# A change to a kernel

A Trainium2 kernel in raw Bass. Each change is traced through the code before it is run; then its result is given, and at the end why.

## The inputs

From the reference program:

~~~python
kernel_name = 'mk_adj_ffn_d1_adj_r2_8df035'
_drawn_inputs = setup_inputs
def setup_inputs(seed: int=0):
    np.random.seed(seed)
    _w = jnp.asarray
    def _rec_inputs():
        import jax
        import jax.numpy as jnp
        _gk = jax.random.key(seed)
        x = 4.136e-05 + 0.9999 * jax.random.normal(jax.random.fold_in(_gk, 1), (4096, 256), jnp.float32)
        _a = jax.random.bernoulli(jax.random.fold_in(_gk, 2), 0.000488281, (4096, 4096))
        _a = jnp.logical_or(_a, jnp.swapaxes(_a, -1, -2))
        _a = jnp.logical_or(_a, jnp.eye(4096, dtype=bool))
        _af = _a.astype(jnp.float32)
        adj = _af
        return (x, adj)
    x, adj = _rec_inputs()
    def _L0_gnn_setup():
        import jax, jax.numpy as jnp
        import numpy as np
        N = 8192
        D_IN = 256
        D_OUT = 256
        AVG_DEG = 32.0
        key = jax.random.key(seed)
        k1, k2, k3, k4 = jax.random.split(key, 4)
        p = AVG_DEG / N
        adjacency = (jax.random.uniform(k1, (N, N)) < p).astype(jnp.float32)
        adjacency = jnp.maximum(adjacency, adjacency.T)
        node_degree = jnp.sum(adjacency, axis=1, keepdims=True) + 1.0
        x = jax.random.normal(k2, (N, D_IN), dtype=jnp.float32)
        W = jax.random.normal(k3, (D_IN, D_OUT), dtype=jnp.float32) * (1.0 / np.sqrt(D_IN))
        b = jax.random.normal(k4, (D_OUT,), dtype=jnp.float32) * 0.01
        return {'x': x, 'adjacency': adjacency, 'node_degree': node_degree, 'W': W, 'b': b}
    _L0_gnn_all = _L0_gnn_setup()
    _L0_gnn_in = {k: v for k, v in _L0_gnn_all.items() if k in ('W', 'b')}
    del _L0_gnn_all
    def _L0_ffn_setup():
        import jax, jax.numpy as jnp
        import numpy as np
        IN_DIM = 256
        HID = 512
        E = 16
        TOPK = 2
        key = jax.random.key(seed)
        ks = jax.random.split(key, 8)
        s = 0.02
        x = jax.random.normal(ks[0], (4, 1024, IN_DIM), dtype=jnp.float32)
        Wr = jax.random.normal(ks[1], (IN_DIM, E), dtype=jnp.float32) * s
        br = jnp.zeros((E,), dtype=jnp.float32)
        W1 = jax.random.normal(ks[2], (E, IN_DIM, HID), dtype=jnp.float32) * s
        b1 = jnp.zeros((E, HID), dtype=jnp.float32)
        W2 = jax.random.normal(ks[3], (E, HID, IN_DIM), dtype=jnp.float32) * s
        b2 = jnp.zeros((E, IN_DIM), dtype=jnp.float32)
        return {'x': x, 'Wr': Wr, 'br': br, 'W1': W1, 'b1': b1, 'W2': W2, 'b2': b2}
    _L0_ffn_all = _L0_ffn_setup()
    _L0_ffn_in = {k: v for k, v in _L0_ffn_all.items() if k in ('Wr', 'br', 'W1', 'b1', 'W2', 'b2')}
    del _L0_ffn_all
    return {'x': x, 'adj': adj, 'L0_gnn_W': _L0_gnn_in['W'], 'L0_gnn_b': _L0_gnn_in['b'], 'L0_ffn_Wr': _L0_ffn_in['Wr'], 'L0_ffn_br': _L0_ffn_in['br'], 'L0_ffn_W1': _L0_ffn_in['W1'], 'L0_ffn_b1': _L0_ffn_in['b1'], 'L0_ffn_W2': _L0_ffn_in['W2'], 'L0_ffn_b2': _L0_ffn_in['b2']}
def setup_inputs(seed=0):
    import zlib
    import numpy as np
    out = dict(_drawn_inputs(seed))
    spreads = {'L0_ffn_br': (0.0, 0.287), 'L0_ffn_b1': (0.0, 0.8), 'L0_ffn_b2': (0.0, 0.272)}
    factors = {'L0_gnn_b': 8.0}
    for name, (base, spread) in spreads.items():
        noise = np.random.default_rng([zlib.crc32(name.encode()), seed]).standard_normal(out[name].shape)
        drawn = base * np.exp(spread * noise) if base else spread * noise
        out[name] = jnp.asarray(drawn.astype(out[name].dtype))
    for name, factor in factors.items():
        out[name] = (out[name] * factor).astype(out[name].dtype)
    return out
~~~

## The kernel

This version passes the check below. Parts that the changes do not touch are left out, as marked.

~~~python
from contextlib import ExitStack
import numpy as np
import concourse.bass as bass
from concourse import mybir
ALU = mybir.AluOpType
ACT = mybir.ActivationFunctionType
AX_X = mybir.AxisListType.X
F32 = mybir.dt.float32
F16 = mybir.dt.float16
I32 = mybir.dt.int32
U32 = mybir.dt.uint32
P = 128
N = 4096
D = 256
E = 16
H = 512
TOPK = 2
T = N // P
DC = D // P
HC = H // P
CH = 4
CW = N // CH
JC = CW // P
G = 2 * CH
XC = CH
XT = T // XC
HW = D + 2
EPS = 1e-5
CAP = N
BLOCKS = N * TOPK // P + E - 1
U = 8
ROUNDS = (BLOCKS + U - 1) // U
SPARE = ROUNDS * U - N * TOPK // P
PLACES = E * CAP + SPARE * P
LW = 16
SX = 2.0 ** 11
SW = 2.0 ** 8
SH = 2.0 ** 6
def build(nc, x, adj, gnn_W, gnn_b, Wr, br, W1, b1, W2, b2, out):
    ctx = ExitStack()
    def sb(name, shape, dt):
        return ctx.enter_context(nc.sbuf_tensor(name, shape, dt))
    def sem(name):
        return ctx.enter_context(nc.semaphore(name))
    feats = nc.dram_tensor("feats", (N + P, 2 * D), F32, kind="Internal").ap()
    lists = nc.dram_tensor("lists", (PLACES, LW), I32, kind="Internal").ap()
    results = nc.dram_tensor("results", (TOPK * N + P, D), F32, kind="Internal").ap()
    w1h = sb("w1h", [P, E * DC * H], F16)
    w1l = sb("w1l", [P, E * DC * H], F16)
    w2h = sb("w2h", [P, E * HC * D], F16)
# ... lines 51 to 70 stand in the diff
    wg = sb("wg", [P, DC, D], F32)
    gb = sb("gb", [P, D], F32)
# ... lines 73 to 78 stand in the diff
    ones16 = sb("ones16", [P, P], F16)
    iota_e = sb("iota_e", [P, E], F32)
    iota_p = sb("iota_p", [P, 1], F32)
    thr = sb("thr", [P, T], F32)
    mhalf = sb("mhalf", [P, XT], F32)
    zrow = hl[:, :, :].rearrange("p a b -> p (a b)").bitcast(F32)
    mean = sb("mean", [P, T], F32)
    rstd = sb("rstd", [P, T], F32)
# ... lines 87 to 92 stand in the diff
    eT = sb("eT", [P, D], F32)
    x1, xf = pooled, xs
    pay = sb("pay", [P, 2 * D], F16)
    base = sb("base", [P, 2, D], F32)
# ... lines 97 to 106 left out
    i8 = sb("i8", [P, 8], U32)
    sc = sb("sc", [P, 8], F32)
# ... lines 109 to 116 stand in the diff
    posf = sb("posf", [P, 2], F32)
    posi = sb("posi", [P, 2], I32)
    tok = sb("tok", [P, TOPK, 2], F32)
    tok_step = sb("tok_step", [P, TOPK, 2], F32)
    place = sb("place", [P, 2, LW], I32)
    cnt = sb("cnt", [P, E], F32)
# ... lines 123 to 137 stand in the diff
    q_o = banks[6:8]
    S = {}
    def ev(name):
        if name not in S:
            S[name] = sem(name)
        return S[name]
    def after(eng, name, t):
# ... lines 145 to 156 stand in the diff
    def landed4(eng, sems, q, r):
        eng.wait_ge(sems[r % 4], (q * (U // 4) + r // 4 + 1) * 16)
    def landed(eng, sems, q, r):
        eng.wait_ge(sems[r], (q + 1) * 16)
    FC = N // P // 4
    y_v = results[0:TOPK * N, :].rearrange("(p k j) d -> p k (j d)", p=P, k=FC)
    out_v = out.rearrange("(p k j) d -> p k (j d)", p=P, k=FC)
    ybuf = [w2h[:, :].bitcast(F32)[:, k * 8 * D:(k + 1) * 8 * D] for k in range(4)]
    obuf = [w2l[:, :].bitcast(F32)[:, k * 4 * D:(k + 1) * 4 * D] for k in range(4)]
    x_v = x.rearrange("(n p) d -> p n d", p=P)
    consts = [(wg[:, :, :], gnn_W.rearrange("(c p) n -> p c n", p=P)),
              (wr[:, :, :], Wr.rearrange("(c p) n -> p c n", p=P)),
              (b2s[:, :], b2),
              (gb[:, :], gnn_b.rearrange("(a d) -> a d", a=1).broadcast_to([P, D])),
              (brb[:, :], br.rearrange("(a d) -> a d", a=1).broadcast_to([P, E]))]
# ... lines 172 to 181 left out
    def is_(t, cond):
        return cond(t) if isinstance(t, int) else True
    def over_blocks(eng, step):
        for r in range(U):
            step(0, r)
# ... lines 187 to 193 stand in the diff
    def exists(q, r):
        return not isinstance(q, int) or 0 <= U * q + r < BLOCKS
    def blk(q, r):
        return q * U + r
# ... lines 198 to 261 stand in the diff
        with sp.Fori(1, ROUNDS - 1) as q:
            for r in range(U):
                load_list(q, r)
        for r in range(BLOCKS - U * (ROUNDS - 1)):
            load_list(ROUNDS - 1, r)
# ... lines 267 to 281 stand in the diff
    def _(pe):
        def transposes(t, c):
            pe.wait_ge(ev("cast"), t * CH + c + 1)
# ... lines 285 to 302 left out
        def logits(s):
            after(pe, "xf_T_copied", s)
            if is_(s, lambda s: s >= 1):
                after(pe, "run_counted", s - 1)
            for c in range(DC):
# ... lines 308 to 322 stand in the diff
            has_s = is_(s, lambda s: 0 <= s < T)
            has_r = is_(r, lambda r: 0 <= r < T)
            for g in range(G):
                c, half = divmod(g, 2)
                if has_t and not half:
# ... lines 328 to 330 left out
                        transposes(t2, c2)
# ... lines 332 to 338 stand in the diff
                        both = [lambda: pe.matmul(ps_acc[odd][:, 0:D + 1], w, xh[:, j, 0:D + 1],
# ... lines 340 to 351 left out
                if g == 3 and has_s:
# ... lines 353 to 360 stand in the diff
        transposes(0, 0)
        transposes(0, 1)
# ... lines 363 to 380 stand in the diff
                low = xgT[:, r % 2, D + c * P:D + (c + 1) * P]
# ... lines 382 to 387 left out
        def hidden_T(q, r):
            after(pe, "gelued", blk(q, r))
            if not isinstance(q, int) or blk(q, r) >= 2:
                after(pe, "low_cut", blk(q, r) - 2)
            for c in range(HC):
                mm = pe.transpose(q_g[r % 2][:, c * P:(c + 1) * P], hg[r % 2][:, c * P:(c + 1) * P], id32[:, :])
            mm.then_inc(ev("hidden_T"), 1)
        def expert_out(q, r):
            after(pe, "low_cut", blk(q, r))
# ... lines 397 to 426 stand in the diff
        def cast(t, c):
            landed(act, a_in, t, c)
            if is_(t, lambda t: t * CH + c >= 2):
                act.wait_ge(ev("transposed"), t * CH + c - 1)
            act.activation(a16[:, c % 2, :], abuf[:, c * CW:(c + 1) * CW], ACT.Copy).then_inc(ev("cast"), 1)
# ... lines 432 to 446 left out
        def high_part(s):
# ... lines 448 to 450 left out
            act.activation(pay[:, 0:D], xf[:, :], ACT.Copy).then_inc(ev("high_made"), 1)
        def exps(s):
# ... lines 453 to 473 stand in the diff
            has_r = is_(r, lambda r: 0 <= r < T)
            for g in range(G):
                if g == 0 and has_r:
                    copy_xf_T(r)
                if g % 2 == 0:
                    t2, c2 = step_up(t, g // 2, 3)
                    if is_(t2, lambda t2: t2 < T):
                        cast(t2, c2)
                if g == 1 and has_r:
                    exps(r)
# ... lines 484 to 494 stand in the diff
            step(i * 2, 0, i)
# ... lines 496 to 498 left out
        def gelu(q, r):
            after(act, "biased", blk(q, r))
            if not isinstance(q, int) or blk(q, r) >= 2:
                after(act, "hidden_T", blk(q, r) - 2)
            act.activation(hg[r % 2], hb[r % 2], ACT.Gelu).then_inc(ev("gelued"), 1)
        def cut_high(q, r):
            after(act, "hidden_T", blk(q, r))
            if not isinstance(q, int) or blk(q, r) >= 2:
                after(act, "expert_out", blk(q, r) - 2)
# ... lines 508 to 517 stand in the diff
        V = dve
        def tile_of(c):
            return (xin if c < 2 else xin2), (c % 2) * XT
        def stats(c):
# ... lines 522 to 529 left out
            V.tensor_tensor(mean[:, c * XT:(c + 1) * XT], m_e, m_o, ALU.add).then_inc(ev("mean_sum"), 1)
# ... lines 531 to 536 stand in the diff
            V.tensor_tensor(dif8[:, :], dif8[:, :], dif8[:, :], ALU.mult).then_inc(ev("dif2"), 1)
            after(V, "dif2", c)
            after(V, "var_sum", c)
            V.scalar_tensor_tensor(out=var8[:, c, :], in0=dif8[:, :], scalar=D / 4.0, in1=var8[:, c, :],
                                   op0=ALU.mult, op1=ALU.add).then_inc(ev("var_made"), 1)
            after(V, "var_made", c)
            V.tensor_scalar(var8[:, c, :], var8[:, c, :], 1.0 / D, EPS, ALU.mult, ALU.add)\
# ... lines 544 to 557 stand in the diff
            V.wait_ge(ev("transposed"), t * CH + c + 1)
# ... lines 559 to 571 stand in the diff
                after(V, "xf_T", s - 1)
# ... lines 573 to 601 left out
        def norm_x1(s, odd):
            after(V, "x1_rstd", s)
            V.tensor_scalar(xf[:, :], x1[:, :], mv[:, 0:1], vr[:, 1:2], ALU.subtract, ALU.mult)\
# ... lines 605 to 611 stand in the diff
            after(V, "logits", s)
            V.scalar_tensor_tensor(out=lg[:, :], in0=ps_S[:, 0:E], scalar=1.0 / SX, in1=brb[:, :],
                                   op0=ALU.mult, op1=ALU.add).then_inc(ev("lg_made"), 1)
# ... lines 615 to 618 left out
        def top2(s):
# ... lines 620 to 635 left out
            V.tensor_scalar(sc[:, 5:7], p8[:, 0:2], sc[:, 4:5], None, ALU.mult).then_inc(ev("top_w"), 1)
            after(V, "top_if", s)
            V.tensor_scalar(oh[:, 0, :], iota_e[:, :], i2[:, 0:1], None, ALU.is_equal).then_inc(ev("hot0"), 1)
            V.tensor_scalar(oh[:, 1, :], iota_e[:, :], i2[:, 1:2], None, ALU.is_equal).then_inc(ev("hot1"), 1)
# ... lines 640 to 650 stand in the diff
            after(V, "place_base", s)
            V.tensor_tensor(run[:, :], ps_S[:, 2 * E:3 * E], run[:, :], ALU.add).then_inc(ev("run_counted"), 1)
# ... lines 653 to 663 left out
            after(V, "place1", s)
# ... lines 665 to 675 stand in the diff
            s, r = t - 1, t - 2
            has_s = is_(s, lambda s: 0 <= s < T)
            has_r = is_(r, lambda r: 0 <= r < T)
            for g in range(G):
                if g % 2 == 0:
                    t2, c2 = step_up(t, g // 2, 1)
                    if is_(t2, lambda t2: t2 < T and (t2, c2) != (0, 1)):
                        copy_chunk(t2, c2)
                if g == 0 and has_s:
                    pool_x(s, 1 - odd)
                if g == 1 and has_r:
                    top1(r)
                if g == 2 and has_r:
                    top2(r)
                if g == 4 and has_s:
                    graph_add(s, 1 - odd)
                if g == 5 and has_r:
# ... lines 693 to 700 stand in the diff
                               op0=ALU.mult, op1=ALU.add).then_inc(ev("table_step"), 1)
        V.wait_ge(ev("table_step"), 1)
        V.wait_ge(ev("w_cut"), T)
        V.tensor_tensor(over, cnt[:, :].unsqueeze(2).broadcast_to([P, E, T]),
                        thr[:, :].unsqueeze(1).broadcast_to([P, E, T]), ALU.is_gt).then_inc(ev("table_step"), 1)
# ... lines 706 to 713 stand in the diff
        V.wait_ge(ev("table_step"), 5)
        V.tensor_scalar(cum[:, :], cum[:, :], iota_p[:, 0:1], None, ALU.is_le).then_inc(ev("table_step"), 1)
        V.wait_ge(ev("table_step"), 6)
        V.tensor_reduce(tbl[:, 0:1], cum[:, :], AX_X, ALU.add).then_inc(ev("table_step"), 1)
# ... lines 718 to 734 stand in the diff
            if not isinstance(q, int) or blk(q, r) >= 2:
# ... lines 736 to 742 stand in the diff
            V.scalar_tensor_tensor(out=hb[r % 2], in0=q_h[r % 2][:, :], scalar=1.0 / (SX * SW),
                                   in1=b1all[:, bass.ds(e * H, H)],
                                   op0=ALU.mult, op1=ALU.add).then_inc(ev("biased"), 1)
        def cut_low(q, r):
            after(V, "high_cut", blk(q, r))
            V.scalar_tensor_tensor(out=hl[:, r % 2, :], in0=q_g[r % 2][:, :], scalar=SH, in1=hh[:, r % 2, :],
                                   op0=ALU.mult, op1=ALU.subtract).then_inc(ev("low_cut"), 1)
        def weigh(q, r):
            after(V, "expert_out", blk(q, r))
# ... lines 752 to 770 stand in the diff
            if k >= 4:
# ... lines 772 to 776 left out
    def _(pool):
        L = pool
# ... lines 779 to 781 left out
        L.affine_select(out=id32[:, :], in_=id32[:, :], compare_op=ALU.not_equal, fill=1.0, base=0,
                        pattern=[[-1, P]], channel_multiplier=1).then_inc(ev("p_id32"), 1)
        L.wait_ge(ev("p_id32"), 2)
        L.tensor_copy(id16[:, :], id32[:, :]).then_inc(ev("constants"), 1)
        L.wait_ge(ev("p_ones16"), 1)
        L.affine_select(out=before[:, :], in_=ones16[:, :], compare_op=ALU.is_gt, fill=0.0, base=0,
                        pattern=[[1, P]], channel_multiplier=-1).then_inc(ev("constants"), 1)
# ... lines 789 to 798 left out
        L.iota(run[:, :], [[CAP, E]], base=0, channel_multiplier=0, allow_small_or_imprecise_dtypes=True)\
         .then_inc(ev("constants"), 1)
        L.iota(thr[:, :], [[P, T]], base=0, channel_multiplier=0, allow_small_or_imprecise_dtypes=True)\
# ... lines 802 to 837 stand in the diff
            n = DC * H
# ... lines 839 to 848 left out
        def list_tokens(s):
# ... lines 850 to 853 left out
            for k in range(TOPK):
                L.indirect_dma_start(lists, bass.IndirectOffsetOnAxis(ap=posi[:, k:k + 1].bitcast(U32), axis=0),
# ... lines 856 to 862 stand in the diff
                cut_weights(t, odd, e)
            if is_(s, lambda s: 0 <= s < T):
                rstd1(s)
            if is_(r, lambda r: 0 <= r < T):
                list_tokens(r)
            if is_(s, lambda s: 0 <= s < T):
                store_feats(s)
            if is_(r, lambda r: 0 <= r < T):
# ... lines 871 to 911 stand in the diff
_OUTS = [((N, D), 'float32')]
# ... lines 913 to 930 left out
~~~

## The check

Each version is built for the chip and then run in the instruction-level simulator with its race detector on. The run must end, and the outputs must be finite and agree with the reference within bounds. A version can fail by a data race, a semaphore race, a deadlock, NaN or inf, wrong values, a read of memory that it has not written, or a refusal by the build. The simulator fills memory that was never written with NaN and refuses most reads of bytes that still belong to an earlier tile.

## Change 1, to the kernel above

~~~diff
--- before.py
+++ after.py
@@ -51,20 +51,19 @@
     w2l = sb("w2l", [P, E * HC * D], F16)
     xin = w2h[:, :].bitcast(F32).rearrange("p (n d) -> p n d", d=D)
     xin2 = w2l[:, :].bitcast(F32).rearrange("p (n d) -> p n d", d=D)
-    pads = w1l[:, :].bitcast(I32).rearrange("p (q w) -> p q w", w=LW)
-    pads2 = w1h[:, 0:SPARE * LW * 2].bitcast(I32).rearrange("p (q w) -> p q w", w=LW)
+    pads = w1l[:, (E * DC * H - 2 * P * LW):].bitcast(I32).rearrange("p (q w) -> p q w", w=LW)
     xparts = sb("xparts", [P, T * (HW + D)], F16)
     xh = xparts[:, 0:T * HW].rearrange("p (n w) -> p n w", w=HW)
     xl = xparts[:, T * HW:T * (HW + D)].rearrange("p (n w) -> p n w", w=D)
     b1all = xparts[:, 0:2 * E * H].bitcast(F32)
     abuf = sb("abuf", [P, CH * CW], F32)
-    xg = [abuf[:, k * 2 * D:(k + 1) * 2 * D] for k in range(4)]
+    xg = [abuf[:, k * 2 * D:(k + 1) * 2 * D] for k in range(U)]
     xg16 = [g[:, 0:D].bitcast(F16) for g in xg]
-    hb = [abuf[:, 8 * D + k * H:8 * D + (k + 1) * H] for k in range(2)]
-    hg = [abuf[:, 12 * D + k * H:12 * D + (k + 1) * H] for k in range(2)]
     a16 = sb("a16", [P, 2, CW], F16)
     at = sb("at", [P, 2, CW], F16)
     wst = sb("wst", [P, DC * H], F32)
+    hb = [a16[:, k, :].bitcast(F32) for k in range(2)]
+    hg = [wst[:, k * H:(k + 1) * H] for k in range(2)]
     xgT, hh = at[:, :, 0:2 * D], at[:, :, 2 * D:2 * D + H]
     hl = sb("hl", [P, 2, H], F16)
     info = sb("info", [P, U, 3], I32)
@@ -73,6 +72,9 @@
     wr = sb("wr", [P, DC, E], F32)
     brb = sb("brb", [P, E], F32)
     b2s = sb("b2s", [E, D], F32)
+    b2l = sb("b2l", [E, D], F16)
+    b2hl = sb("b2hl", [2 * E, D], F16)
+    sel = sb("sel", [2 * E, E], F16)
     id32 = sb("id32", [P, P], F32)
     id16 = sb("id16", [P, P], F16)
     before = sb("before", [P, P], F16)
@@ -87,6 +89,8 @@
     st6 = sb("st6", [P, XC, XT, 6], F32)
     var8 = sb("var8", [P, XC, XT], F32)
     dif8 = sb("dif8", [P, XT], F32)
+    minus = sb("minus", [P, T], F32)
+    shift0 = sb("shift0", [P, T], F32)
     xt = sb("xt", [P, 2, D], F32)
     xs = sb("xs", [P, D], F32)
     pooled = sb("pooled", [P, D], F32)
@@ -109,8 +113,6 @@
     i2 = sb("i2", [P, 2], F32)
     oh = sb("oh", [P, 2, E], F32)
     msk = sb("msk", [P, E], F16)
-    cmb = sb("cmb", [P, E], F32)
-    cT = sb("cT", [E, P], F32)
     run = sb("run", [P, E], F32)
     posb = sb("posb", [P, E], F32)
     junk = sb("junk", [P, 2, E], F32)
@@ -123,15 +125,14 @@
     nblk = sb("nblk", [P, E], F32)
     cum = sb("cum", [P, E], F32)
     tbl = sb("tbl", [P, 8], F32)
-    tabi = sb("tabi", [P, 2], I32)
-    tab = wst[0:1, E * T + E * E:E * T + E * E + 2 * P].bitcast(I32)
+    tab = pay[0:1, :].bitcast(I32)
     over = wst[:, 0:E * T].rearrange("p (e m) -> p e m", m=T)
-    tri = wst[:, E * T:E * T + E * E].rearrange("p (e f) -> p e f", f=E)
+    tri = st6.rearrange("p c k s -> p (c k s)").bitcast(F16)[:, 0:E * E].rearrange("p (e f) -> p e f", f=E)
     tmp3 = wst[:, 0:E * E].rearrange("p (e f) -> p e f", f=E)
     banks = [ctx.enter_context(nc.psum_tensor(f"bank{i}", [P, 512], F32)) for i in range(8)]
     ps_tp = [b[:, :].bitcast(F16) for b in banks[0:2]]
     ps_acc = banks[2:4]
-    ps_T, ps_Z, ps_S, ps_B = banks[4:8]
+    ps_T, ps_Z, ps_S, ps_R = banks[4:8]
     q_x = [b[:, :].bitcast(F16) for b in banks[0:2]]
     q_h = banks[2:4]
     q_g = banks[4:6]
@@ -145,12 +146,13 @@
         eng.wait_ge(ev(name), t + 1)
     def passed(eng):
         eng.sem_inc(ev("passed"), 1)
-    CONSTANTS = 16
+    CONSTANTS = 12
     x_in = [sem(f"x_in{c}") for c in range(XC)]
     a_in = [sem(f"a_in{c}") for c in range(CH)]
     xt_in = [sem(f"xt_in{c}") for c in range(2)]
+    base_out = [sem(f"base_out{c}") for c in range(2)]
     lst_in = [sem(f"lst_in{c}") for c in range(U)]
-    xg_in = [sem(f"xg_in{c}") for c in range(4)]
+    xg_in = [sem(f"xg_in{c}") for c in range(U)]
     stored = [sem(f"stored{c}") for c in range(4)]
     y_in = [sem(f"y_in{c}") for c in range(4)]
     y_out = [sem(f"y_out{c}") for c in range(4)]
@@ -187,7 +189,7 @@
         with eng.Fori(1, ROUNDS - 1) as q:
             for r in range(U):
                 step(q, r)
-        for r in range(BLOCKS + 1 - U * (ROUNDS - 1)):
+        for r in range(BLOCKS + 2 - U * (ROUNDS - 1)):
             step(ROUNDS - 1, r)
     def shift(q, r, k):
         return q + (r + k) // U, (r + k) % U
@@ -198,64 +200,56 @@
     block = ctx.enter_context(nc.Block())
     @block.sync
     def _(sp):
+        def load_x(c):
+            sp.dma_start(xin[:, c * XT:(c + 1) * XT, :] if c < 2 else xin2[:, (c - 2) * XT:(c - 1) * XT, :],
+                         x_v[:, c * XT:(c + 1) * XT, :]).then_inc(x_in[c], 16)
+        def load_adj0(c):
+            sp.dma_start(abuf[:, c * CW:(c + 1) * CW], adj[0:P, c * CW:(c + 1) * CW]).then_inc(a_in[c], 16)
+        load_x(0)
+        load_adj0(0)
+        load_x(1)
+        load_x(2)
+        load_adj0(1)
+        load_x(3)
         for dst, src in consts[0:2]:
             sp.dma_start(dst, src).then_inc(ev("consts_in"), 16)
-        for c in range(XC):
-            sp.dma_start(xin[:, c * XT:(c + 1) * XT, :] if c < 2 else xin2[:, (c - 2) * XT:(c - 1) * XT, :],
-                         x_v[:, c * XT:(c + 1) * XT, :]).then_inc(x_in[c], 16)
-            sp.dma_start(abuf[:, c * CW:(c + 1) * CW], adj[0:P, c * CW:(c + 1) * CW]).then_inc(a_in[c], 16)
+        load_adj0(2)
+        load_adj0(3)
         for dst, src in consts[2:]:
             sp.dma_start(dst, src).then_inc(ev("consts_in"), 16)
         def load_adj(t, c):
             sp.wait_ge(ev("cast"), t * CH - CH + c + 1)
             sp.dma_start(abuf[:, c * CW:(c + 1) * CW],
                          adj[bass.ds(t * P, P), c * CW:(c + 1) * CW]).then_inc(a_in[c], 16)
-        def load_weights(t, odd):
+        def load_weights(t, odd, e):
             if is_(t, lambda t: t > 0):
                 after(sp, "w_cut", t - 1)
-            if odd:
-                e = t // 2
-                sp.dma_start(wst[:, :].rearrange("p (c n) -> p c n", c=HC),
-                             W2[bass.ds(e, 1), :, :].rearrange("a (c p) n -> p (a c) n", p=P)).then_inc(ev("w_in"), 16)
-            else:
-                e = t // 2
-                sp.dma_start(wst[:, :].rearrange("p (c n) -> p c n", c=DC),
-                             W1[bass.ds(e, 1), :, :].rearrange("a (c p) n -> p (a c) n", p=P)).then_inc(ev("w_in"), 16)
-        def step(t, odd):
-            if is_(t, lambda t: t >= T):
-                return
+            W, c = ((W1, DC), (W2, HC))[odd]
+            sp.dma_start(wst[:, :].rearrange("p (c n) -> p c n", c=c),
+                         W[bass.ds(e, 1), :, :].rearrange("a (c p) n -> p (a c) n", p=P)).then_inc(ev("w_in"), 16)
+        def step(t, odd, e):
             if is_(t, lambda t: t > 0):
                 for c in range(CH):
                     load_adj(t, c)
             if is_(t, lambda t: t >= 2):
                 after(sp, "x1_made", t - 2)
             sp.dma_start(xt[:, odd, :], x[bass.ds(t * P, P), :]).then_inc(xt_in[odd], 16)
-            load_weights(t, odd)
-        def step_i(t, odd):
-            step(t, odd)
+            load_weights(t, odd, e)
         for t in (0, 1):
-            step_i(t, t)
+            step(t, t, 0)
         with sp.Fori(1, T // 2) as i:
-            for odd in (0, 1):
-                t = i * 2 + odd
-                for c in range(CH):
-                    load_adj(t, c)
-                after(sp, "x1_made", t - 2)
-                sp.dma_start(xt[:, odd, :], x[bass.ds(t * P, P), :]).then_inc(xt_in[odd], 16)
-                after(sp, "w_cut", t - 1)
-                W, c = ((W1, DC), (W2, HC))[odd]
-                sp.dma_start(wst[:, :].rearrange("p (c n) -> p c n", c=c),
-                             W[bass.ds(i, 1), :, :].rearrange("a (c p) n -> p (a c) n", p=P)).then_inc(ev("w_in"), 16)
+            step(i * 2, 0, i)
+            step(i * 2 + 1, 1, i)
+        sp.wait_ge(ev("b2_cut"), 1)
+        sp.dma_start(b2hl[E:2 * E, :], b2l[:, :]).then_inc(ev("b2_in"), 16)
         sp.wait_ge(ev("multiplied"), T * CH)
         sp.dma_start(b1all, b1.rearrange("(a e) h -> a (e h)", a=1).broadcast_to([P, E * H])).then_inc(ev("b1_in"), 16)
         sp.wait_ge(ev("table_made"), 1)
-        sp.dma_start(tab[0:1, :], tabi[:, :]).then_inc(ev("table_in"), 16)
-        sp.wait_ge(ev("table_in"), 16)
         sp.wait_ge(ev("listed"), 16 * 2 * T)
         def load_list(q, r):
             if not isinstance(q, int) or q > 0:
                 landed4(sp, stored, q - 1, r)
-            row = sp.value_load(tab[0:1, bass.ds(blk(q, r) * 2, 1)], min_val=0, max_val=PLACES - P)
+            row = sp.value_load(tab[0:1, bass.ds(blk(q, r), 1)], min_val=0, max_val=PLACES - P)
             sp.dma_start(info[:, r, :], lists[bass.ds(row, P), 0:3]).then_inc(lst_in[r], 16)
         for r in range(U):
             load_list(0, r)
@@ -267,15 +261,15 @@
         for n in range(BLOCKS - 4, BLOCKS):
             landed4(sp, stored, *divmod(n, U))
         after(sp, "expert_out", BLOCKS - 1)
+        def load_results(k):
+            sp.dma_start(ybuf[k % 4], y_v[:, k, :]).then_inc(y_in[k % 4], 16)
+        for k in range(4):
+            load_results(k)
         for k in range(FC):
-            if k >= 4:
-                after(sp, "summed", k - 4)
-            sp.dma_start(ybuf[k % 4], y_v[:, k, :]).then_inc(y_in[k % 4], 16)
-            if k >= 1:
-                after(sp, "summed", k - 1)
-                sp.dma_start(out_v[:, k - 1, :], obuf[(k - 1) % 4]).then_inc(y_out[(k - 1) % 4], 16)
-        after(sp, "summed", FC - 1)
-        sp.dma_start(out_v[:, FC - 1, :], obuf[(FC - 1) % 4]).then_inc(y_out[(FC - 1) % 4], 16)
+            after(sp, "summed", k)
+            sp.dma_start(out_v[:, k, :], obuf[k % 4]).then_inc(y_out[k % 4], 16)
+            if k + 4 < FC:
+                load_results(k + 4)
         for k in range(4):
             sp.wait_ge(y_out[k], 16 * (FC // 4))
     @block.tensor
@@ -308,15 +302,10 @@
                 mm = pe.matmul(ps_S[:, 0:E], eT[:, c * P:(c + 1) * P], wr[:, c, :], start=c == 0, stop=c == DC - 1)
             mm.then_inc(ev("logits"), 1)
         def rank(s):
-            after(pe, "combine_made", s)
+            after(pe, "mask_made", s)
             pe.matmul(ps_S[:, E:2 * E], before[:, :], msk[:, :], start=True, stop=True)
-            pe.matmul(ps_S[:, 2 * E:3 * E], ones16[:, :], msk[:, :], start=True, stop=True)
-            if is_(s, lambda s: s >= 1):
-                after(pe, "base_made", s - 1)
-            pe.transpose(ps_B[0:E, D:D + P], cmb[:, :], id32[:, :]).then_inc(ev("ranked"), 1)
-        def bias2(s):
-            after(pe, "combine_T_copied", s)
-            pe.matmul(ps_B[:, 0:D], cT[:, :], b2s[:, :], start=True, stop=True).then_inc(ev("bias2"), 1)
+            pe.matmul(ps_S[:, 2 * E:3 * E], ones16[:, :], msk[:, :], start=True, stop=True)\
+              .then_inc(ev("ranked"), 1)
         def step(t, odd):
             s, r = t - 1, t - 2
             has_t = is_(t, lambda t: t < T)
@@ -332,7 +321,7 @@
                     if c == 0 and is_(t, lambda t: t >= 2):
                         after(pe, "acc_read", t - 2)
                     if isinstance(t, int) and t == 0:
-                        after(pe, "xparts_made", c)
+                        after(pe, f"x_cut{c}", 0)
                 if has_t:
                     for j in range(g * JC // 2, (g + 1) * JC // 2):
                         w = at[:, c % 2, (j % JC) * P:(j % JC + 1) * P]
@@ -353,8 +342,6 @@
                     graph_out(s)
                 if g == 4 and has_r:
                     rank(r)
-                if g == 6 and has_r:
-                    bias2(r)
                 if g == 7 and has_s:
                     xf_T(s)
         pe.wait_ge(ev("constants"), CONSTANTS)
@@ -363,18 +350,18 @@
         pe.wait_ge(ev("consts_in"), 16 * len(consts))
         over_tiles(pe, step)
         def tokens_T(q, r):
-            landed4(pe, xg_in, q, r)
+            landed(pe, xg_in, q, r)
             if not isinstance(q, int) or blk(q, r) >= 2:
                 after(pe, "tokens_T_copied", blk(q, r) - 2)
             for c in range(2 * DC):
-                mm = pe.transpose(q_x[r % 2][:, c * P:(c + 1) * P], xg16[r % 4][:, c * P:(c + 1) * P], id16[:, :])
+                mm = pe.transpose(q_x[r % 2][:, c * P:(c + 1) * P], xg16[r][:, c * P:(c + 1) * P], id16[:, :])
             mm.then_inc(ev("tokens_T"), 1)
         def hidden(q, r):
             after(pe, "tokens_T_copied", blk(q, r))
             if not isinstance(q, int) or blk(q, r) >= 2:
                 after(pe, "biased", blk(q, r) - 2)
             passed(pe)
-            e = pe.value_load(tab[0:1, bass.ds(blk(q, r) * 2 + 1, 1)], min_val=0, max_val=E - 1)
+            e = pe.value_load(tab[0:1, bass.ds(blk(q, r) + P, 1)], min_val=0, max_val=E - 1)
             n = 0
             for c in range(DC):
                 high = xgT[:, r % 2, c * P:(c + 1) * P]
@@ -397,30 +384,35 @@
             if not isinstance(q, int) or blk(q, r) >= 2:
                 after(pe, "weighted", blk(q, r) - 2)
             passed(pe)
-            e = pe.value_load(tab[0:1, bass.ds(blk(q, r) * 2 + 1, 1)], min_val=0, max_val=E - 1)
+            e = pe.value_load(tab[0:1, bass.ds(blk(q, r) + P, 1)], min_val=0, max_val=E - 1)
             n = 0
+            pe.matmul(q_o[r % 2][:, 0:D], sel[:, bass.ds(e, 1)].broadcast_to([2 * E, P]), b2hl[:, :], start=True, stop=False)
             for c in range(HC):
                 high, low = hh[:, r % 2, c * P:(c + 1) * P], hl[:, r % 2, c * P:(c + 1) * P]
                 wh = w2h[:, bass.ds(e * (HC * D) + c * D, D)]
                 wl = w2l[:, bass.ds(e * (HC * D) + c * D, D)]
                 for a, w in ((high, wh), (high, wl), (low, wh)):
-                    mm = pe.matmul(q_o[r % 2][:, 0:D], a, w, start=n == 0, stop=n == 3 * HC - 1)
+                    mm = pe.matmul(q_o[r % 2][:, 0:D], a, w, start=False, stop=n == 3 * HC - 1)
                     n += 1
             mm.then_inc(ev("expert_out"), 1)
-        pe.wait_ge(ev("table_in"), 16)
-        after(pe, "base_made", T - 1)
-        after(pe, "run_counted", T - 1)
+        pe.wait_ge(ev("table_step"), 11)
+        for k in range(2):
+            mm = pe.matmul(ps_R[0:1, k * P:(k + 1) * P], tbl[:, 3 + k:4 + k], id32[:, :], start=True, stop=True)
+        mm.then_inc(ev("table_T"), 1)
+        pe.wait_ge(ev("table_made"), 1)
+        pe.wait_ge(ev("b2_in"), 16)
+        pe.wait_ge(ev("sel_made"), 3)
         tokens_T(0, 0)
         def bstep(q, r):
-            prev, nxt = shift(q, r, -1), shift(q, r, 1)
-            if exists(*prev):
-                hidden_T(*prev)
+            prev, prev2, nxt = shift(q, r, -1), shift(q, r, -2), shift(q, r, 1)
             if exists(q, r):
                 hidden(q, r)
             if exists(*nxt):
                 tokens_T(*nxt)
             if exists(*prev):
-                expert_out(*prev)
+                hidden_T(*prev)
+            if exists(*prev2):
+                expert_out(*prev2)
         over_blocks(pe, bstep)
     @block.scalar
     def _(act):
@@ -453,21 +445,28 @@
             after(act, "max_made", s)
             act.activation(ex[:, :], lg[:, :], ACT.Exp, bias=sc[:, 0:1], accum_out=sc[:, 1:2])\
                .then_inc(ev("exps_made"), 1)
-        def copy_combine_T(s):
-            after(act, "ranked", s)
-            if is_(s, lambda s: s >= 1):
-                after(act, "bias2", s - 1)
-            act.activation(cT[:, :], ps_B[0:E, D:D + P], ACT.Copy, scale=0.5).then_inc(ev("combine_T_copied"), 1)
+        def halve_base(s, odd):
+            after(act, "residual_made", s)
+            act.activation(base[:, odd, :], base[:, odd, :], ACT.Copy, scale=0.5).then_inc(ev("base_made"), 1)
+        def scale_x(c):
+            src = (xin if c < 2 else xin2)[:, (c % 2) * XT:(c % 2 + 1) * XT, :]
+            after(act, "x_shift", c)
+            for k in range(XT):
+                n = c * XT + k
+                last = act.activation(src[:, k, :], src[:, k, :], ACT.Identity, scale=rstd[:, n:n + 1],
+                                      bias=shift0[:, n:n + 1])
+            last.then_inc(ev("x_scaled"), 1)
+            after(act, "x_scaled", c)
+            act.activation(xh[:, c * XT:(c + 1) * XT, 0:D], src, ACT.Copy).then_inc(ev("xh_made"), 1)
         cast(0, 0)
+        scale_x(0)
         cast(0, 1)
-        for c in range(XC):
-            after(act, "x_scaled", c)
-            src = (xin if c < 2 else xin2)[:, (c % 2) * XT:(c % 2 + 1) * XT, :]
-            act.activation(xh[:, c * XT:(c + 1) * XT, 0:D], src, ACT.Copy).then_inc(ev("xh_made"), 1)
-            if c == 0:
-                cast(0, 2)
-        act.wait_ge(ev("lists_filled"), 32)
-        act.wait_ge(ev("xparts_made"), XC)
+        scale_x(1)
+        cast(0, 2)
+        scale_x(2)
+        scale_x(3)
+        act.wait_ge(ev("consts_in"), 16 * len(consts))
+        act.activation(b2hl[0:E, :], b2s[:, :], ACT.Copy, scale=SW).then_inc(ev("b2_high"), 1)
         def step(t, odd, e):
             s, r = t - 1, t - 2
             has_s = is_(s, lambda s: 0 <= s < T)
@@ -484,11 +483,13 @@
                 if g == 2 and has_s:
                     copy_pooled_T(s)
                 if g == 3 and is_(t, lambda t: t < T):
+                    if isinstance(t, int) and t == 1:
+                        for c in range(XC):
+                            after(act, f"x_cut{c}", 0)
                     cut_weights(t, odd, e)
-                if g == 5 and has_r:
-                    copy_combine_T(r)
                 if g == 7 and has_s:
                     high_part(s)
+                    halve_base(s, 1 - odd)
         for t in (0, 1):
             step(t, t, 0)
         with act.Fori(1, T // 2 - 1) as i:
@@ -508,10 +509,10 @@
             act.activation(hh[:, r % 2, :], q_g[r % 2][:, :], ACT.Copy, scale=SH).then_inc(ev("high_cut"), 1)
         def bstep(q, r):
             prev = shift(q, r, -1)
+            if exists(q, r):
+                gelu(q, r)
             if exists(*prev):
                 cut_high(*prev)
-            if exists(q, r):
-                gelu(q, r)
         over_blocks(act, bstep)
     @block.vector
     def _(dve):
@@ -531,6 +532,9 @@
             V.tensor_tensor(dif8[:, :], m_e, m_o, ALU.subtract).then_inc(ev("dif"), 1)
             V.tensor_tensor(var8[:, c, :], v_e, v_o, ALU.add).then_inc(ev("var_sum"), 1)
             after(V, "mean_sum", c)
+            V.tensor_scalar(minus[:, c * XT:(c + 1) * XT], mean[:, c * XT:(c + 1) * XT], -0.5, None, ALU.mult)\
+             .then_inc(ev("minus_made"), 1)
+            after(V, "minus_made", c)
             V.tensor_scalar(mean[:, c * XT:(c + 1) * XT], mean[:, c * XT:(c + 1) * XT], 0.5, None, ALU.mult)\
              .then_inc(ev("mean_made"), 1)
             after(V, "dif", c)
@@ -544,14 +548,11 @@
              .then_inc(ev("var_eps"), 1)
             after(V, "var_eps", c)
             V.tensor_scalar(var8[:, c, :], var8[:, c, :], SX ** -2, None, ALU.mult).then_inc(ev("var_ready"), 1)
-        def scale_x(c):
-            src, k0 = tile_of(c)
-            after(V, "rstd_made", c)
-            after(V, "mean_made", c)
-            for k in range(XT):
-                last = V.tensor_scalar(src[:, k + k0, :], src[:, k + k0, :], mean[:, c * XT + k:c * XT + k + 1],
-                                       rstd[:, c * XT + k:c * XT + k + 1], ALU.subtract, ALU.mult)
-            last.then_inc(ev("x_scaled"), 1)
+        def low_x(eng, c):
+            after(eng, "xh_made", c)
+            src = (xin if c < 2 else xin2)[:, (c % 2) * XT:(c % 2 + 1) * XT, :]
+            eng.tensor_tensor(xl[:, c * XT:(c + 1) * XT, :], src, xh[:, c * XT:(c + 1) * XT, 0:D], ALU.subtract)\
+               .then_inc(ev(f"x_cut{c}"), 1)
         V.memset(zrow, 0.0).then_inc(ev("zeros_made"), 1)
         V.memset(xh[:, :, D:D + 2], 1.0).then_inc(ev("ones_made"), 1)
         def copy_chunk(t, c):
@@ -559,13 +560,15 @@
             if is_(t, lambda t: t * CH + c >= 2):
                 V.wait_ge(ev("multiplied"), t * CH + c - 1)
             V.tensor_copy(at[:, c % 2, :], ps_tp[c % 2]).then_inc(ev("at_made"), 1)
-        stats(0)
-        copy_chunk(0, 0)
         for c in range(XC):
-            if c + 1 < XC:
-                stats(c + 1)
-            scale_x(c)
-        copy_chunk(0, 1)
+            stats(c)
+            if c < 2:
+                copy_chunk(0, c)
+        low_x(V, 1)
+        low_x(V, 3)
+        after(V, "b2_high", 0)
+        V.scalar_tensor_tensor(out=b2l[:, :], in0=b2s[:, :], scalar=SW, in1=b2hl[0:E, :],
+                               op0=ALU.mult, op1=ALU.subtract).then_inc(ev("b2_cut"), 1)
         def pool_x(s, odd):
             V.wait_ge(xt_in[odd], s // 2 * 16 + 16 if isinstance(s, int) else (s - odd) * 8 + 16)
             if is_(s, lambda s: s >= 1):
@@ -605,7 +608,7 @@
              .then_inc(ev("xf_made"), 1)
             after(V, "xf_made", s)
             if is_(s, lambda s: s >= 2):
-                V.wait_ge(ev("base_out"), (s - 1) * 16)
+                V.wait_ge(base_out[odd], (s - odd) // 2 * 16 if isinstance(s, int) else (s - odd) * 8)
             V.scalar_tensor_tensor(out=base[:, odd, :], in0=xf[:, :], scalar=1.0 / SX, in1=x1[:, :],
                                    op0=ALU.mult, op1=ALU.add).then_inc(ev("residual_made"), 1)
         def top1(s):
@@ -640,11 +643,6 @@
             after(V, "hot1", s)
             after(V, "hot0", s)
             V.tensor_tensor(msk[:, :], oh[:, 0, :], oh[:, 1, :], ALU.add).then_inc(ev("mask_made"), 1)
-            after(V, "top_w", s)
-            V.tensor_scalar(cmb[:, :], oh[:, 0, :], sc[:, 5:6], None, ALU.mult).then_inc(ev("combine0"), 1)
-            after(V, "combine0", s)
-            V.scalar_tensor_tensor(out=cmb[:, :], in0=oh[:, 1, :], scalar=sc[:, 6:7], in1=cmb[:, :],
-                                   op0=ALU.mult, op1=ALU.add).then_inc(ev("combine_made"), 1)
         def places(s):
             after(V, "ranked", s)
             V.tensor_tensor(posb[:, :], ps_S[:, E:2 * E], run[:, :], ALU.add).then_inc(ev("place_base"), 1)
@@ -665,11 +663,6 @@
             V.tensor_copy(posi[:, :], posf[:, :]).then_inc(ev("placed"), 1)
             after(V, "rows_put", s)
             V.tensor_tensor(tok[:, :, :], tok[:, :, :], tok_step[:, :, :], ALU.add).then_inc(ev("token_next"), 1)
-        def finish_base(s, odd):
-            after(V, "bias2", s)
-            after(V, "residual_made", s)
-            V.scalar_tensor_tensor(out=base[:, odd, :], in0=base[:, odd, :], scalar=0.5, in1=ps_B[:, 0:D],
-                                   op0=ALU.mult, op1=ALU.add).then_inc(ev("base_made"), 1)
         V.wait_ge(ev("constants"), CONSTANTS)
         V.wait_ge(ev("consts_in"), 16 * len(consts))
         def step(t, odd):
@@ -693,8 +686,6 @@
                     places(r)
                 if g == 6 and has_s:
                     norm_x1(s, 1 - odd)
-                if g == 7 and has_r:
-                    finish_base(r, odd)
         over_tiles(V, step)
         after(V, "run_counted", T - 1)
         V.scalar_tensor_tensor(out=cnt[:, :], in0=iota_e[:, :], scalar=-float(CAP), in1=run[:, :],
@@ -706,8 +697,8 @@
         V.wait_ge(ev("table_step"), 2)
         V.tensor_reduce(nblk[:, :], over, AX_X, ALU.add).then_inc(ev("table_step"), 1)
         V.wait_ge(ev("table_step"), 3)
-        V.wait_ge(ev("tri_made"), 1)
-        V.tensor_tensor(tmp3, tri[:, :, :], nblk[:, :].unsqueeze(1).broadcast_to([P, E, E]), ALU.mult)\
+        after(V, "tri_made", 0)
+        V.tensor_tensor(tmp3, tri, nblk[:, :].unsqueeze(1).broadcast_to([P, E, E]), ALU.mult)\
          .then_inc(ev("table_step"), 1)
         V.wait_ge(ev("table_step"), 4)
         V.tensor_reduce(cum[:, :], tmp3, AX_X, ALU.add).then_inc(ev("table_step"), 1)
@@ -718,17 +709,16 @@
         V.tensor_tensor_reduce(out=junk[:, 0, :], in0=cum[:, :], in1=nblk[:, :], scale=1.0, scalar=0.0,
                                op0=ALU.mult, op1=ALU.add, accum_out=tbl[:, 1:2]).then_inc(ev("table_step"), 1)
         V.wait_ge(ev("table_step"), 8)
+        V.tensor_scalar(tbl[:, 4:5], tbl[:, 0:1], float(E - 1), None, ALU.min).then_inc(ev("table_step"), 1)
         V.tensor_scalar(tbl[:, 2:3], iota_p[:, 0:1], tbl[:, 1:2], float(P), ALU.subtract, ALU.mult)\
          .then_inc(ev("table_step"), 1)
-        V.wait_ge(ev("table_step"), 9)
-        V.wait_ge(ev("table_step"), 7)
+        V.wait_ge(ev("table_step"), 10)
         V.scalar_tensor_tensor(out=tbl[:, 3:4], in0=tbl[:, 0:1], scalar=float(CAP), in1=tbl[:, 2:3],
                                op0=ALU.mult, op1=ALU.add).then_inc(ev("table_step"), 1)
-        V.tensor_scalar(tabi[:, 1:2], tbl[:, 0:1], float(E - 1), None, ALU.min).then_inc(ev("table_step"), 1)
-        V.wait_ge(ev("table_step"), 10)
-        V.wait_ge(ev("table_step"), 11)
-        V.tensor_copy(tabi[:, 0:1], tbl[:, 3:4]).then_inc(ev("table_made"), 1)
-        V.wait_ge(ev("table_in"), 16)
+        after(V, "table_T", 0)
+        V.wait_ge(ev("feats_out"), 16 * T)
+        V.tensor_copy(tab[:, :], ps_R[0:1, 0:2 * P]).then_inc(ev("table_made"), 1)
+        after(V, "table_made", 0)
         V.wait_ge(ev("b1_in"), 16)
         def copy_tokens_T(q, r):
             after(V, "tokens_T", blk(q, r))
@@ -736,7 +726,7 @@
                 after(V, "hidden", blk(q, r) - 2)
             V.tensor_copy(xgT[:, r % 2, :], q_x[r % 2][:, 0:2 * D]).then_inc(ev("tokens_T_copied"), 1)
         def bias1(q, r):
-            e = V.value_load(tab[0:1, bass.ds(blk(q, r) * 2 + 1, 1)], min_val=0, max_val=E - 1)
+            e = V.value_load(tab[0:1, bass.ds(blk(q, r) + P, 1)], min_val=0, max_val=E - 1)
             after(V, "hidden", blk(q, r))
             if not isinstance(q, int) or blk(q, r) >= 2:
                 after(V, "gelued", blk(q, r) - 2)
@@ -752,19 +742,19 @@
             if not isinstance(q, int) or blk(q, r) >= 4:
                 landed4(V, stored, *shift(q, r, -4))
             V.scalar_tensor_tensor(out=orow[r % 4], in0=q_o[r % 2][:, 0:D], scalar=info[:, r, 2:3].bitcast(F32),
-                                   in1=xg[r % 4][:, D:2 * D], op0=ALU.mult, op1=ALU.add)\
+                                   in1=xg[r][:, D:2 * D], op0=ALU.mult, op1=ALU.add)\
              .then_inc(ev("weighted"), 1)
         copy_tokens_T(0, 0)
         def bstep(q, r):
-            prev, nxt = shift(q, r, -1), shift(q, r, 1)
-            if exists(*prev):
-                cut_low(*prev)
+            prev, prev2, nxt = shift(q, r, -1), shift(q, r, -2), shift(q, r, 1)
             if exists(q, r):
                 bias1(q, r)
             if exists(*nxt):
                 copy_tokens_T(*nxt)
             if exists(*prev):
-                weigh(*prev)
+                cut_low(*prev)
+            if exists(*prev2):
+                weigh(*prev2)
         over_blocks(V, bstep)
         for k in range(FC):
             landed(V, y_in, k // 4, k % 4)
@@ -802,36 +792,48 @@
          .then_inc(ev("constants"), 1)
         L.memset(mhalf[:, :], -0.5).then_inc(ev("constants"), 1)
         L.memset(place[:, :, :], 0).then_inc(ev("constants"), 1)
-        Q = E * CAP // P
-        L.memset(pads[:, :, :], 0).then_inc(ev("pads_zero"), 1)
-        L.memset(pads2[:, :, :], 0).then_inc(ev("pads_zero"), 1)
-        L.wait_ge(ev("pads_zero"), 2)
+        L.memset(sel[:, :], 0.0).then_inc(ev("sel_made"), 1)
+        for k in range(2):
+            L.wait_ge(ev("sel_made"), 1 + k)
+            L.affine_select(out=sel[:, :], in_=sel[:, :], compare_op=ALU.not_equal, fill=SH, base=-E * k,
+                            pattern=[[-1, E]], channel_multiplier=1).then_inc(ev("sel_made"), 1)
+        L.memset(pads, 0).then_inc(ev("pads_zero"), 1)
+        after(L, "pads_zero", 0)
         for w, first in ((0, N), (1, TOPK * N)):
-            L.iota(pads[:, :, w], [[0, Q // P], [1, P]], base=first, channel_multiplier=0).then_inc(ev("constants"), 1)
-            L.iota(pads2[:, :, w], [[0, SPARE]], base=first, channel_multiplier=1).then_inc(ev("constants"), 1)
+            L.iota(pads[:, :, w], [[1, P]], base=first, channel_multiplier=0).then_inc(ev("pads_made"), 1)
         def rstd0(c):
             after(L, "var_ready", c)
-            L.tensor_tensor(rstd[:, c * XT:(c + 1) * XT], var8[:, c, :], mhalf[:, :], ALU.pow)\
-             .then_inc(ev("rstd_made"), 1)
+            cols = slice(c * XT, (c + 1) * XT)
+            L.tensor_tensor(rstd[:, cols], var8[:, c, :], mhalf[:, :], ALU.pow).then_inc(ev("rstd_made"), 1)
+            after(L, "rstd_made", c)
+            after(L, "minus_made", c)
+            L.tensor_tensor(shift0[:, cols], minus[:, cols], rstd[:, cols], ALU.mult).then_inc(ev("x_shift"), 1)
         def low0(c):
             after(L, "xh_made", c)
             src = (xin if c < 2 else xin2)[:, (c % 2) * XT:(c % 2 + 1) * XT, :]
             L.tensor_tensor(xl[:, c * XT:(c + 1) * XT, :], src, xh[:, c * XT:(c + 1) * XT, 0:D], ALU.subtract)\
-             .then_inc(ev("xparts_made"), 1)
+             .then_inc(ev(f"x_cut{c}"), 1)
         rstd0(0)
-        for c in range(XC):
-            if c + 1 < XC:
-                rstd0(c + 1)
-            low0(c)
-        L.wait_ge(ev("constants"), CONSTANTS)
-        L.dma_start(lists[0:E * CAP, :].rearrange("(p q) w -> p q w", q=Q), pads).then_inc(ev("lists_filled"), 16)
-        L.dma_start(lists[E * CAP:PLACES, :].rearrange("(q p) w -> p q w", p=P), pads2)\
+        rstd0(1)
+        low0(0)
+        rstd0(2)
+        rstd0(3)
+        low0(2)
+        L.wait_ge(ev("pads_made"), 2)
+        L.dma_start(lists[0:E * CAP, :].rearrange("(a p q) w -> p a q w", p=P, q=P),
+                    pads.unsqueeze(1).broadcast_to([P, E * CAP // P // P, P, LW])).then_inc(ev("lists_filled"), 16)
+        L.dma_start(lists[E * CAP:PLACES, :].rearrange("(p q) w -> p q w", q=P), pads[0:SPARE, :, :])\
          .then_inc(ev("lists_filled"), 16)
         L.wait_ge(ev("zeros_made"), 1)
         L.dma_start(feats[N:N + P, :], zrow).then_inc(ev("spare_rows"), 16)
-        L.wait_ge(ev("lists_filled"), 32)
+        L.wait_ge(ev("constants"), CONSTANTS)
         L.wait_ge(ev("ones_made"), 1)
-        L.wait_ge(ev("xparts_made"), XC)
+        L.memset(tri, 1.0).then_inc(ev("tri_ones"), 1)
+        after(L, "tri_ones", 0)
+        L.affine_select(out=tri, in_=tri, compare_op=ALU.is_ge, fill=0.0, base=0,
+                        pattern=[[1, E], [-1, E]], channel_multiplier=0).then_inc(ev("tri_made"), 1)
+        for c in range(XC):
+            after(L, f"x_cut{c}", 0)
         def cut_weights(t, odd, e):
             after(L, "w_scaled", t)
             high, low = ((w1h, w1l), (w2h, w2l))[odd]
@@ -856,7 +858,7 @@
                                      place[:, k, :], None).then_inc(ev("listed"), 16)
         def store_base(s, odd):
             after(L, "base_made", s)
-            L.dma_start(feats[bass.ds(s * P, P), D:2 * D], base[:, odd, :]).then_inc(ev("base_out"), 16)
+            L.dma_start(feats[bass.ds(s * P, P), D:2 * D], base[:, odd, :]).then_inc(base_out[odd], 16)
         def step(t, odd, e):
             s, r = t - 1, t - 2
             if is_(t, lambda t: t < T):
@@ -871,41 +873,38 @@
                 store_base(r, odd)
         for t in (0, 1):
             step(t, t, 0)
+        L.wait_ge(ev("lists_filled"), 32)
         with L.Fori(1, T // 2 - 1) as i:
             step(i * 2, 0, i)
             step(i * 2 + 1, 1, i)
         for t in range(T - 2, T + 2):
             step(t, t % 2, t // 2)
-        L.wait_ge(ev("w_cut"), T)
-        L.memset(tri, 1.0).then_inc(ev("p_tri"), 1)
-        L.wait_ge(ev("p_tri"), 1)
-        L.affine_select(out=tri, in_=tri, compare_op=ALU.is_ge, fill=0.0, base=0,
-                        pattern=[[1, E], [-1, E]], channel_multiplier=0).then_inc(ev("tri_made"), 1)
         L.wait_ge(ev("feats_out"), 16 * T)
-        L.wait_ge(ev("base_out"), 16 * T)
+        for odd in (0, 1):
+            L.wait_ge(base_out[odd], 16 * T // 2)
         L.wait_ge(ev("spare_rows"), 16)
         def gather(q, r):
             landed(L, lst_in, q, r)
-            if not isinstance(q, int) or blk(q, r) >= 4:
-                after(L, "weighted", blk(q, r) - 4)
+            if not isinstance(q, int) or q > 0:
+                after(L, "weighted", blk(q - 1, r))
             passed(L)
-            L.indirect_dma_start(xg[r % 4], None, feats,
+            L.indirect_dma_start(xg[r], None, feats,
                                  bass.IndirectOffsetOnAxis(ap=info[:, r, 0:1].bitcast(U32), axis=0))\
-             .then_inc(xg_in[r % 4], 16)
+             .then_inc(xg_in[r], 16)
         def store_results(q, r):
             after(L, "weighted", blk(q, r))
             passed(L)
             L.indirect_dma_start(results, bass.IndirectOffsetOnAxis(ap=info[:, r, 1:2].bitcast(U32), axis=0),
                                  orow[r % 4], None, bounds_check=TOPK * N - 1, oob_is_err=False)\
              .then_inc(stored[r % 4], 16)
-        for r in range(2):
+        for r in range(3):
             gather(0, r)
         def bstep(q, r):
-            nxt, prev = shift(q, r, 2), shift(q, r, -1)
+            nxt, prev2 = shift(q, r, 3), shift(q, r, -2)
             if exists(*nxt):
                 gather(*nxt)
-            if exists(*prev):
-                store_results(*prev)
+            if exists(*prev2):
+                store_results(*prev2)
         over_blocks(L, bstep)
     ctx.close()
 _INS = ['x', 'adj', 'L0_gnn_W', 'L0_gnn_b', 'L0_ffn_Wr', 'L0_ffn_br', 'L0_ffn_W1', 'L0_ffn_b1', 'L0_ffn_W2', 'L0_ffn_b2']
~~~

### Trace

1. Hunks in order:
   - Aliases: `pads` is the tail of `w1l`, `xg` has 8 slots in `abuf`, `hb` sits in `a16`, `hg` in `wst`.
   - New tensors: `b2l`, `b2hl`, `sel`, `minus`, `shift0`. `cmb`, `cT`, `tabi` go.
   - `tab` moves to `pay`, `tri` to `st6`, bank 7 becomes `ps_R`.
   - Semaphores: CONSTANTS 12, `base_out` split by parity, `xg_in` per slot. Block loops gain one trip.
   - SP: load order, `b2hl` DMA, no table DMA, final loop.
   - PE: combine transpose and bias matmul go; expert bias joins `expert_out`; two table matmuls; block order.
   - ACT: `scale_x`, `halve_base`, `b2hl` high half. DVE: `low_x`, `b2l`, table in fp32, `tab` copy.
   - Pool: `sel`, `pads`, `shift0`, early `tri`, gathers three ahead.

2. Shapes. `w1l` has 16384 fp16; `pads` starts at 12288 and gives 2048 int32 = 128×16. `xg`: 8×512 = 4096 fp32, all of `abuf`. `hb[k]`: 1024 fp16 = 512 fp32 = H. `hg`: 2×512 fills `wst`. `tab`: 512 fp16 = 256 int32 = 2P. `tri`: 256 of the 384 fp16 in `st6`. All fit.

3. Space. The four weight tensors take 131072 B, `xparts` 32896, `abuf` 16384, `a16`+`at`+`wst` 12288, `hl` 2048, `info` 96, `wg`+`gb`+`wr`+`brb`+`b2s` 4288, `id32` with three fp16 matrices 1280, iotas/`thr`/`mhalf` 228, `mean`/`rstd`/`st6`/`var8`/`dif8` 1184, and `xt`,`xs`,`pooled`,`eT`,`pay`,`base` 8192. That is 209956. The new ones add 512+512+32+256 = 1312, giving 211268. The small printed ones add about 900, so about 212160 of about 212800 (about 208 KiB, the Trainium skill's SBUF page). Lines 97 to 106 are left out; net growth is 728 B. About 650 B remain for unseen tensors, which cannot be settled; it stays a risk.

4. Do the lists come out right? BLOCKS = 79, ROUNDS = 10, SPARE = 16, PLACES = 67584. The fill views 65536 rows as (a=4, p=128, q=128), source `[P,4,P,LW]`, value first+q. Each aligned group of 128 rows carries N..N+127, as before. The spare part is 16×128 = 2048 rows from `pads[0:16]`. The DMAs wait `pads_made` 2, and both iotas follow `pads_zero`.

5. Can weights overwrite `pads` while the fill reads it? Pool steps 0 and 1 use e=0, far below the start of expert 12 at 12288. `L.wait_ge(ev("lists_filled"), 32)` precedes the loop, and the first `list_tokens` is at t=2. Nothing remains in `w1h` that needed ACT's removed wait.

6. Startup order. ACT does `scale_x(0)` before `cast(0, 1)`; it needs `x_shift` 1, from Pool `rstd0(0)`, from DVE `stats(0)`. DVE's `copy_chunk(0,0)` needs transposed 1, from `cast(0,0)` and Pool's constants, issued before `rstd0`. `copy_chunk(0,1)` needs cast 2, free after `scale_x(0)`. Pool's `low0(0)` needs xh_made 1; `rstd0(2)` follows, then `scale_x(2)`. `cast(0,2)` needs transposed 1. No cycle.
   The arithmetic: x·rstd + (−0.5·sum)·rstd equals (x−mean)·rstd. `mean` is overwritten only after `minus_made`.

7. Who frees `xin`/`xin2`? The last readers are `low0(0)`, `low0(2)`, `low_x(1)`, `low_x(3)`. ACT waits all four `x_cut` before its t=1 cut, Pool before its first cut, and PE waits `x_cut{c}` for its eight tiles at t=0. The ones columns come from DVE ahead of `at_made`, which orders PE's read.

8. `tri` in `st6`: Pool writes after `rstd0(3)`, which waited `var_ready` 4 and `minus_made` 4. Those sit behind `dif2`, `var_sum` and `mean_sum`, the readers of `st6`. Lines 573 to 601 compute x1's statistics and are left out; whether they use `st6` cannot be read. DVE reads `tri` after `tri_made`.

9. CONSTANTS: the four pad iotas left that semaphore, 16−4 = 12. `sel` reaches 3 on its own: fill at p=e, then p=e+16, value SH.

10. Bias arithmetic. Old: base = 0.5·residual + 0.5·Σw·b2, counted in both result rows. New: base = 0.5·residual, and each product adds SH·SW·b2 before the row's weight, in the same scale as `hh`·`w2h`. The sum of two rows matches. The bias matmul has K=32, M=128 with a step-0 stationary operand, `start=True`; the twelve after use `start=False` on the same columns. `b2hl` rows 0–15 come from ACT after all consts; rows 16–31 by DMA after `b2_cut`; PE waits `b2_in` and `sel_made` 3. The fp16 values are a few hundred at most.

11. Base buffer. `halve_base(s)` waits `residual_made`, and Pool's store waits `base_made`. `norm_x1(2, 0)` waits base_out[0] ≥ 16, store 0. For s=2i−1, odd=1: (2i−2)·8 = 16(i−1), the earlier odd stores. The last odd one, s=31, waits 240 = 15 stores. Pool ends with 256 for each.

12. The removed `cmb` block took `after(V, "top_w", s)` with it. Could `places` read a stale `sc[:, 5:7]`? The weight-writing lines are left out. `ranked` now follows `mask_made`, incremented by a DVE instruction issued after the `top_w` one. The Trainium skill's PSUM page calls the VectorE queue strict FIFO, and engine increments fire on completion. `places` starts with `after(V, "ranked", s)`, which sits behind it.

13. Table. After 8, two ops raise `table_step` to 9 and 10; the wait for 10 precedes `tbl[:, 3:4]`, 11. PE waits 11, so both columns are written. Against the fp32 identity, column k gives a [1,128] row. The highest loaded row is 65536+15·128 = 67456 = PLACES−P, a multiple of 128. Bank 7 is read by DVE after `table_T`; PE's next writes follow `table_made`. `pay` is free after feats_out 512, and Pool's last stores wait on nothing from here. SP, PE and DVE all wait `table_made`; the indices blk and blk+128 match the halves.

14. Do the aliases free in time? `abuf` chunks are cast before `multiplied` 128, which SP awaits before lists. `wst`: DVE waited `w_cut` 32, and `gelu(0)` follows `biased`, after the table reads. `a16`: `bias1` follows `hidden`, later on PE than all transposes.

15. Blocks, middle trip n: PE does hidden(n), tokens_T(n+1), hidden_T(n−1), expert_out(n−2). DVE: bias1(n), copy(n+1), cut_low(n−1), weigh(n−2). ACT: gelu(n), cut_high(n−1). hidden_T(n−1) needs gelued(n−1) and low_cut(n−3), both from earlier trips. expert_out(n−2) needs low_cut(n−2), earlier. cut_high(n−1) needs expert_out(n−3), and `hl` is rewritten after that through `high_cut`. No cycle.
   First trip: prev −1 and prev2 −2 are rejected. Last: BLOCKS+2−72 = 9 trips, ending at 80, whose prev2 is 78.

16. Gather n+3 waits weighted(n−5) and its list, which needs stored(n−5), issued at Pool trip n−3. `xg[r]` is reused only after weighted of block−8. `weigh(n−2)` waits stored(n−6), issued at trip n−4. `info` is rewritten after stored of the same slot.

17. Final loop: result k+4 reloads `ybuf[k % 4]` after summed k; each `y_in` has one load in flight.

18. No printed line yields a fault. The riskiest new access is DVE writing `tab` over `pay` while PE, SP and DVE read it; `V.wait_ge(ev("feats_out"), 16 * T)` and the `table_made` waits close it. The residual risks are space, unseen uses of `st6`, and the step-0 stationary operand. The forecast is a pass.

Verdict before the run: it passes the check (chance of passing: 77 in 100).

### Result

The version passed the check.

## Why change 1 passed

A near version failed with a semaphore race:

~~~text
SemaphoreRace: Pool (I-6031) increments semaphore 235:base_out from 16 to 32 and is not ordered after DVE (I-4820)'s wait for it >= 16, which can be met by Pool (I-5995) (incremented it to 16) and also by this update: on hardware the wait may pass after either.
~~~

From that version to this one:

~~~diff
--- before.py
+++ after.py
@@ -151,4 +151,5 @@
     a_in = [sem(f"a_in{c}") for c in range(CH)]
     xt_in = [sem(f"xt_in{c}") for c in range(2)]
+    base_out = [sem(f"base_out{c}") for c in range(2)]
     lst_in = [sem(f"lst_in{c}") for c in range(U)]
     xg_in = [sem(f"xg_in{c}") for c in range(U)]
@@ -608,5 +609,5 @@
             after(V, "xf_made", s)
             if is_(s, lambda s: s >= 2):
-                V.wait_ge(ev("base_out"), (s - 1) * 16)
+                V.wait_ge(base_out[odd], (s - odd) // 2 * 16 if isinstance(s, int) else (s - odd) * 8)
             V.scalar_tensor_tensor(out=base[:, odd, :], in0=xf[:, :], scalar=1.0 / SX, in1=x1[:, :],
                                    op0=ALU.mult, op1=ALU.add).then_inc(ev("residual_made"), 1)
@@ -858,5 +859,5 @@
         def store_base(s, odd):
             after(L, "base_made", s)
-            L.dma_start(feats[bass.ds(s * P, P), D:2 * D], base[:, odd, :]).then_inc(ev("base_out"), 16)
+            L.dma_start(feats[bass.ds(s * P, P), D:2 * D], base[:, odd, :]).then_inc(base_out[odd], 16)
         def step(t, odd, e):
             s, r = t - 1, t - 2
@@ -880,5 +881,6 @@
             step(t, t % 2, t // 2)
         L.wait_ge(ev("feats_out"), 16 * T)
-        L.wait_ge(ev("base_out"), 16 * T)
+        for odd in (0, 1):
+            L.wait_ge(base_out[odd], 16 * T // 2)
         L.wait_ge(ev("spare_rows"), 16)
         def gather(q, r):
~~~

The weak spot was the `base_out` wait in `norm_x1`. In the kernel before the change, `finish_base` raised `base_made` on DVE. For tile s−1 it ran at `g == 7`, after `norm_x1(s)` at `g == 6`, so store s−1 could not start before the wait for `(s - 1) * 16`.

The change raises `base_made` on ACT in `halve_base`, whose only wait is for `residual_made`. Store 1 may then finish before DVE passes the wait of s=2. With a single `base_out`, stores 0 and 1 both meet `>= 16`. The near version's message says this: Pool (I-6031) raises 16 to 32, unordered after DVE (I-4820)'s wait. I-5995 and I-6031 are likely stores 0 and 1.

This version counts per parity, with `.then_inc(base_out[odd], 16)` and the wait on `base_out[odd]`. At s=2 it waits 16 on `base_out[0]`. That semaphore's next increment is store 2, which needs `halve_base(2)`, hence `residual_made` of tile 2, issued by DVE after the wait. In general, same-parity store s follows the wait of s.

The deciding rule is the message's. The DMA skill page supports it: two DMAs in flight that share one semaphore can satisfy a wait before the earlier one has fully landed.

The trace in hindsight. The forecast was right. Step 11 came nearest: its counts hold (16, 16(i−1), 240, 256), but it never asked whether the next increment of the same semaphore follows the wait. It does, through `residual_made`, while step 18 ranked `tab` as the riskiest access instead.

Step 13 is false in "The highest loaded row is 65536+15·128 = 67456". Loads stop at block 78 and at least 64 blocks hold tokens, so the bound is 65536+14·128 = 67328; it stays within `PLACES - P`. Step 8 also names `dif2` among the readers of `st6`: that instruction reads only `dif8`, and the one that takes `m_e` and `m_o` raises `dif`, which `dif2` follows, so the order it claims still holds.

Steps 3 and 8 rested on left-out lines, and step 12 in part. The pass settles space for the build, and shows no checker fault for `st6` or the step-0 operand; on the chip, not run.

To carry over. When the signal that releases a DMA moves to another engine, check for each wait on the DMA's completion semaphore that each increment the wait does not count is ordered after the wait or after the increments that the wait counts; where that fails with two buffers in flight, one cure is to count each on its own semaphore.
